# A change to a kernel

A Trainium2 kernel in raw Bass. Each change is traced through the code before it is run; then its result is given, and at the end why.

## The inputs

The reference program's inputs, by name, type and shape:

~~~text
L0_attn_x: float32 [2, 1024, 512]
L0_attn_wq: float32 [512, 512]
L0_attn_bq: float32 [512]
L0_attn_wk: float32 [512, 512]
L0_attn_bk: float32 [512]
L0_attn_wv: float32 [512, 512]
L0_attn_bv: float32 [512]
L0_attn_wo: float32 [512, 512]
L0_attn_bo: float32 [512]
L0_ffn_W_router: float32 [512, 8]
L0_ffn_W_gate: float32 [512, 1376]
L0_ffn_W_up: float32 [512, 1376]
L0_ffn_W_down: float32 [1376, 512]
L0_ffn_sA_gate: float32 [512, 8]
L0_ffn_sB_gate: float32 [8, 1376]
L0_ffn_sA_up: float32 [512, 8]
L0_ffn_sB_up: float32 [8, 1376]
L0_ffn_sA_down: float32 [1376, 8]
L0_ffn_sB_down: float32 [8, 512]
L0_ffn_A_gate: float32 [8, 512, 8]
L0_ffn_B_gate: float32 [8, 8, 1376]
L0_ffn_A_up: float32 [8, 512, 8]
L0_ffn_B_up: float32 [8, 8, 1376]
L0_ffn_A_down: float32 [8, 1376, 8]
L0_ffn_B_down: float32 [8, 8, 512]
L0_ffn_expert_bias: float32 [8]
~~~

## The kernel

This version passes the check below. Parts that the changes do not touch are left out, as marked.

~~~python
import math
from contextlib import ExitStack
import concourse.bass as bass
from concourse import mybir
ALU = mybir.AluOpType
ACT = mybir.ActivationFunctionType
F32 = mybir.dt.float32
F32R = mybir.dt.float32r
P = 128
BATCH, SEQ, D = 2, 1024, 512
TOK = BATCH * SEQ
KD = D // P
TILES = TOK // P
TB = SEQ // P
GT = 4
GN = GT * P
GROUPS = TOK // GN
GB = GROUPS // BATCH
HEADS, DK = 16, 32
HC = P // DK
LO = DK // 2
E, R = 8, 8
TOP_K = 2
ER = E * R
DFF = 1376
FC = -(-DFF // P)
NZ = 2 * ER + 2 * R + E
NV = D + NZ
VA = 3 * P
AUG = DK + 1
UPW = 2 * KD * P
UPB = 2 * 2 * P
UPC = UPW + UPB
DNR = ER + 2 * R
DNC = D + DNR
SH = ER
SL = ER + R
SH2 = 96
EPS_LN, EPS = 1e-5, 1e-8
RSCALE = 1.0 / R
STAGE2_LOADS = 9
WO_PART = {TILES - KD + k: k for k in range(KD)}
ROUTE_STEPS = 10
INPUTS = {
# ... lines 45 to 49 left out
def program(nc, dram, out, scr_x, scr_z, scr_att):
    ctx = ExitStack()
    with ctx:
        def sem(name):
            return ctx.enter_context(nc.semaphore(name))
        def sb(name, shape, dt=F32):
            return ctx.enter_context(nc.sbuf_tensor(name, shape, dt))
# ... lines 57 to 60 left out
        kvacc = sb("kvacc", [P, BATCH, KD, AUG])
# ... lines 62 to 66 left out
        place = [-(-nc.sbuf_base // 32) * 32]
        def at(name, shape, dt=F32):
            size = 4 * math.prod(shape[1:])
            t = nc.alloc_sbuf_tensor_at(name, shape, dt, offset=place[0])
            place[0] += -(-size // 32) * 32
            assert place[0] <= nc.sbuf_usable_end, (name, place[0])
            return t
        up_at = place[0]
        up_raw = at("up_raw", [P, FC, UPC])
        base = place[0]
        LATE = -(-2 * KD * D // UPC)
        place[0] = up_at + 4 * (FC - LATE) * UPC
# ... lines 79 to 81 left out
        place[0] = base
# ... lines 83 to 86 left out
        wq_l = at("wq_l", [P, KD, D], F32R)
        qexp = at("qexp", [P, 2, GN])
        den = qexp[:, 0, :]
        m_l_at = place[0]
        m_l = at("m_l", [P, BATCH, KD, D], F32R)
        hrow = at("hrow", [P, P], F32R)
        place[0] = m_l_at + 4 * (2 * KD * D + D)
        qf_at = place[0]
        qf = at("qf", [P, KD, GN])
        qn_h = at("qn_h", [P, KD, GN], F32R)
        qn_l = at("qn_l", [P, KD, GN], F32R)
        end_at = place[0]
        kcur = at("kcur", [P, KD, DK])
        rr = at("rr", [P, GN], F32R)
        x3r = at("x3r", [P, GT, D])
        hcol = at("hcol", [P, KD, DK])
        hcol_at = place[0] - 4 * KD * DK
        place[0] = m_l_at
        w_raw = at("w_raw", [P, 2, KD, D])
        raw_end = place[0]
        place[0] = end_at
        hmask = at("hmask", [P, HC])
        hrow_raw = at("hrow_raw", [P, P])
        bdn_raw = at("bdn_raw", [P, 2, D])
        bv_b = at("bv_b", [P, KD, DK])
        assert place[0] <= hcol_at
        place[0] = base
        wk_h = at("wk_h", [P, KD, D], F32R)
        wk_l = at("wk_l", [P, KD, D], F32R)
# ... lines 116 to 125 left out
        place[0] = raw_end
        kexp = at("kexp", [P, D])
        assert place[0] <= qf_at
        place[0] = qf_at
# ... lines 130 to 135 left out
        place[0] = stage2_at
# ... lines 137 to 163 left out
        place[0] = base
        x4 = at("x4", [P, 2, GT, 2, KD, P], F32R)
        assert place[0] <= wq_at
        up_h = at("up_h", [P, 2, UPC], F32R)
        up_l = at("up_l", [P, 2, UPW], F32R)
# ... lines 169 to 173 left out
        place[0] = max(place[0], qf_at)
# ... lines 175 to 184 left out
        bank = [ctx.enter_context(nc.psum_tensor(f"bank{i}", [P, 512], F32)) for i in range(2)]
        pair = ctx.enter_context(nc.psum_tensor("bank23", [P, 2, 512], F32))
        bank += [pair[:, 0, :], pair[:, 1, :]]
        bank += [ctx.enter_context(nc.psum_tensor(f"bank{i}", [P, 512], F32)) for i in range(4, 8)]
# ... lines 189 to 192 left out
        ps_q, ps_den, ps_exp, ps_att = [bank[0], bank[1]], bank[2], bank[2:6], [bank[6], bank[7]]
# ... lines 194 to 225 left out
        kvacc_done = sem("kvacc_done")
# ... lines 227 to 239 left out
        s2_in = sem("s2_in")
# ... lines 241 to 243 left out
        kvm_done = sem("kvm_done")
# ... lines 245 to 264 left out
        kcur_done = sem("kcur_done")
        den_ready = sem("den_ready")
# ... lines 267 to 271 left out
        qnh_done = sem("qnh_done")
        qnl_done = sem("qnl_done")
        att_ready = sem("att_ready")
        x3r_in = [sem(f"x3r_in{j}") for j in range(GT)]
        xbo_done = sem("xbo_done")
        att_done = sem("att_done")
        att_out = sem("att_out")
        x4_in = sem("x4_in")
        z4_in = sem("z4_in")
        res_in = sem("res_in")
        uph_done = sem("uph_done")
        upl_done = sem("upl_done")
        dnh_done = sem("dnh_done")
        dnl_done = sem("dnl_done")
        g_ready = sem("g_ready")
        u_ready = sem("u_ready")
        silu_done = sem("silu_done")
        h_done = sem("h_done")
        hidh_done = sem("hidh_done")
        hidl_done = sem("hidl_done")
        d_done = sem("d_done")
        wcur_done = sem("wcur_done")
        wexp_ready = sem("wexp_ready")
        wexp_done = sem("wexp_done")
        zw_done = sem("zw_done")
# ... lines 297 to 300 left out
        kvb_done = sem("kvb_done")
        bdn_done = sem("bdn_done")
        out_done = sem("out_done")
        def wait(eng, s, value):
            if not isinstance(value, int) or value > 0:
                eng.wait_ge(s, value)
        def tiles(eng, body):
            body(0, 0, 0)
            body(1, 0, 1)
            with eng.Fori(0, TILES // 2 - 3) as p:
                body(2 * p + 2, p + 1, 0)
                body(2 * p + 3, p + 1, 1)
            for t in range(TILES - 4, TILES):
                body(t, t // 2, t % 2)
        def behind(t, n):
            return not isinstance(t, int) or t >= n
        def ahead(t, n):
            return not isinstance(t, int) or t + n < TILES
        block = ctx.enter_context(nc.Block())
        @block.sync
        def _(sp):
            def load_x(t, s):
                sp.dma_start(xin[:, s, :], dram["x"][bass.ds(t * P, P), :]).then_inc(xin_in[s], 16)
            load_x(0, 0)
            sp.dma_start(ident[:], dram["ident"]).then_inc(ident_in, 16)
# ... lines 326 to 331 left out
            def x3_load(g):
                sp.dma_start(x3[:].rearrange("p t i k n -> p t (i k n)").bitcast(F32), scr_x[:, bass.ds(g * GT, GT)]
                             ).then_inc(x3_in, 16)
            def store_z(t):
                sp.wait_ge(zt_done, t + 1)
                sp.dma_start(scr_z[:, bass.ds(t, 1)], zt[:].rearrange("p (o k) n -> p o (k n)", o=1).bitcast(F32)
                             ).then_inc(scr_zd, 16)
            def stage1(t, s, more=True):
                if more:
                    sp.wait_ge(ln_done, t + 2)
                    load_x(t + 3, 1 - s)
                sp.wait_ge(xtl_done, t + 1)
                sp.dma_start(scr_x[:, bass.ds(t, 1)], xt[:, s:s + 1].rearrange("p o i k n -> p o (i k n)").bitcast(F32)
                             ).then_inc(scr_xd[s], 16)
# ... lines 346 to 353 left out
            def load_ffn(c):
                sp.dma_start(up_raw[:, bass.ds(c, 1)], dram["ffn_up"][:, bass.ds(c, 1)]).then_inc(up_in, 16)
                sp.dma_start(dn_raw[:, bass.ds(c, 1)], dram["ffn_dn"][:, bass.ds(c, 1)]).then_inc(dn_in, 16)
# ... lines 357 to 374 left out
            def x4_load(g):
                sp.dma_start(x4[:, bass.ds(g % 2, 1)].rearrange("p o t i k n -> p (o t) (i k n)").bitcast(F32),
                             scr_x[:, bass.ds(g * GT, GT)]).then_inc(x4_in, 16)
            def z4_load(g):
                sp.dma_start(z4[:].rearrange("p t k n -> p t (k n)").bitcast(F32), scr_z[:, bass.ds(g * GT, GT)]
                             ).then_inc(z4_in, 16)
            def x3r_load(t, s):
                sp.dma_start(x3r[:, s, :], dram["x"][bass.ds(t * P, P), :]).then_inc(x3r_in[s], 16)
            def att_store(g, more):
                for j in range(GT):
                    t = g * GT + j
                    sp.wait_ge(att_done, t + 1)
                    sp.dma_start(scr_att[bass.ds(t * P, P), :], x3r[:, j, :]).then_inc(att_out, 16)
                if more:
                    sp.wait_ge(att_out, 16 * GT * (g + 1))
                    for j in range(GT):
                        x3r_load((g + 1) * GT + j, j)
# ... lines 392 to 410 left out
            def res_load(g):
                sp.dma_start(res[:], scr_att[bass.ds(g * GN, GN), :].rearrange("(j p) n -> p j n", p=P)).then_inc(res_in, 16)
            def store(g):
                for j in range(GT):
                    sp.wait_ge(o_done, g * GT + j + 1)
                    sp.dma_start(out[bass.ds((g * GT + j) * P, P), :], res[:, j, :]).then_inc(out_done, 16)
# ... lines 417 to 429 left out
        def _(pool):
# ... lines 431 to 435 left out
            nc.gpsimd.memset(mhalf[:], -0.5).then_inc(vare_done, 1)
            pool.wait_ge(vare_done, 1)
            def rstd_of(t):
                pool.wait_ge(ln_stats, t + 1)
                nc.gpsimd.tensor_tensor(vare[:], mv[:, 1:2], epsln[:], ALU.add).then_inc(vare_done, 1)
                pool.wait_ge(vare_done, t + 2)
                nc.gpsimd.tensor_tensor(rstd[:], vare[:], mhalf[:], ALU.pow).then_inc(ln_rstd, 1)
            tt = nc.gpsimd.tensor_tensor
            def links(t):
                done = 0
                def link(ins):
                    nonlocal done
                    done += 1
                    ins.then_inc(route_step, 1)
                    pool.wait_ge(route_step, t * ROUTE_STEPS + done)
                return link
            def route(t):
                link = links(t)
                pool.wait_ge(rexp_done, t + 1)
                tt(rden1[:], rexp[:], one[:].to_broadcast([P, E]), ALU.add).then_inc(rden1_done, 1)
                pool.wait_ge(ahead_done, t + 1)
                link(tt(eq[:], eq[:], earlier[:], ALU.mult))
                link(tt(gt[:], gt[:], eq[:], ALU.add))
                for h in (4, 2):
                    link(tt(gt[:, :, 0:h], gt[:, :, 0:h], gt[:, :, h:2 * h], ALU.add))
                tt(rank[:], gt[:, :, 0], gt[:, :, 1], ALU.add).then_inc(rank_done, 1)
                pool.wait_ge(sel_done, t + 1)
                link(tt(ssum[:, 0:4], sel[:, 0:4], sel[:, 4:8], ALU.add))
                link(tt(ssum[:, 0:2], ssum[:, 0:2], ssum[:, 2:4], ALU.add))
                link(tt(ssum[:, 0:1], ssum[:, 0:1], ssum[:, 1:2], ALU.add))
                link(tt(ssum[:, 0:1], ssum[:, 0:1], eps[:], ALU.add))
                link(tt(ssum[:, 0:1], ssum[:, 0:1], lora_rank[:], ALU.mult))
                link(tt(ssum[:, 0:1], ssum[:, 0:1], minus[:], ALU.pow))
                tt(wtok[:, bass.ds(t, 1), :].rearrange("p o e -> p (o e)"), sel[:], ssum[:, 0:1].to_broadcast([P, E]),
                   ALU.mult).then_inc(route_done, 1)
            rstd_of(0)
            for dst, name in ((bk_b, "bk"), (eb_b, "ebias")):
                pool.dma_start(dst[:], dram[name].to_broadcast([P, dst.shape[1]])).then_inc(consts_in, 16)
            pool.dma_start(earlier[:].rearrange("p a b -> p (a b)"),
                           dram["earlier"].rearrange("o a b -> o (a b)").to_broadcast([P, E * E])).then_inc(consts_in, 16)
            pool.dma_start(bq_c[:], dram["bq"]).then_inc(consts_in, 16)
            rstd_of(1)
            with pool.Fori(0, TILES - 2) as t:
                rstd_of(t + 2)
                route(t)
            route(TILES - 2)
            route(TILES - 1)
            def key_sums(g):
                wait(pool, den_ready, g)
                sums = kvacc[:, bass.ds(g // GB, 1), :, DK:AUG].rearrange("p o k n -> p (o k) n")
                tt(kcur[:], hcol[:], sums.to_broadcast([P, KD, DK]), ALU.mult).then_inc(kcur_done, 1)
            def residual(g):
                for j in range(GT):
                    pool.wait_ge(x3r_in[j], 16 * (g + 1))
                    nc.gpsimd.tensor_tensor(x3r[:, j, :], x3r[:, j, :], bo_b[:], ALU.add).then_inc(xbo_done, 1)
            pool.wait_ge(bdn_done, 1)
            pool.wait_ge(kvacc_done, TILES // 2 + 1)
            def normalised_lo(g):
                for c in range(KD):
                    pool.wait_ge(qnh_done, g * KD + c + 1)
                    tt(qn_l[:, c, :], qf[:, c, :], qn_h[:, c, :].bitcast(F32), ALU.subtract).then_inc(qnl_done, 1)
            pool.wait_ge(s2_in, 16 * STAGE2_LOADS)
            key_sums(0)
            normalised_lo(0)
            residual(0)
            with pool.Fori(1, GROUPS) as g:
                key_sums(g)
                normalised_lo(g)
                residual(g)
        @block.scalar
        def _(act):
            def round_to(dst, src):
                return nc.scalar.activation(dst, src, ACT.Copy)
            def shared_cols(st):
                return st[:, :, 1, SH:].rearrange("p a (b c) -> p a b c", c=32)[:, :, :, 0:R]
            def tokens_hi(t, s, uses):
                act.wait_ge(xt_ready, t + 1)
                wait(act, scr_xd[s], 16 * uses)
                round_to(xt_h[:, s].rearrange("p k n -> p (k n)"), ps_xt[:]).then_inc(xth_done, 1)
            def lora_hi(t):
                act.wait_ge(zf_done, t + 1)
                round_to(zst[:, :, :, 0:ER], zf[:].unsqueeze(2).to_broadcast([P, 2, 2, ER]))
                round_to(shared_cols(zst), zs[:].unsqueeze(2).to_broadcast([P, 2, 2, R])).then_inc(zhi_done, 1)
            def lora_out(t):
                act.wait_ge(zt_ready, t + 1)
                act.wait_ge(scr_zd, 16 * (t + 1))
                round_to(zt[:].rearrange("p k n -> p (k n)"), ps_zt[:]).then_inc(zt_done, 1)
            def stage1(t, half, s):
# ... lines 524 to 526 left out
                if isinstance(t, int) and t in WO_PART:
                    k = WO_PART[t]
                    act.wait_ge(s2_in, 16 * STAGE2_LOADS)
                    round_to(wo_h[:, k], w_raw[:, 0, k]).then_inc(woh_done, 1)
                act.wait_ge(kb_done, t + 1)
                nc.scalar.activation(krelu[:], kb[:], ACT.Relu, scale=-1.0).then_inc(krelu_done, 1)
                act.wait_ge(krelu_done, t + 1)
                wait(act, kf_done, t)
                nc.scalar.activation(kexp[:], krelu[:], ACT.Exp, scale=-1.0).then_inc(kexp_done, 1)
                if ahead(t, 1) and not first:
# ... lines 537 to 558 left out
            def kvt_hi(b):
                act.wait_ge(kvt_ready, b + 1)
                wait(act, m_ready, b * KD)
                round_to(kvt_h[:].rearrange("p k n -> p (k n)"), ps_kvt[:]).then_inc(kvt_h_done, 1)
            def m_hi(b, cs):
                for c in cs:
                    act.wait_ge(m_ready, b * KD + c + 1)
                    round_to(m_h[:, b, c], ps_m[b][c][:]).then_inc(m_h_done, 1)
# ... lines 567 to 573 left out
            def queries(g, cs=range(KD)):
                for c in cs:
                    n = g * KD + c
                    act.wait_ge(q_ready, n + 1)
                    wait(act, q_done, n - 1)
                    nc.scalar.activation(qexp[:, c % 2, :], ps_q[c % 2][:], ACT.Relu, scale=-1.0,
                                         bias=nbq[:, c:c + 1]).then_inc(qrelu_done, 1)
                    act.wait_ge(qrelu_done, n + 1)
                    nc.scalar.activation(qexp[:, c % 2, :], qexp[:, c % 2, :], ACT.Exp, scale=-1.0).then_inc(qexp_done, 1)
            def normalised(g, more=True):
                act.wait_ge(rden_done, g + 1)
                round_to(rr[:], den).then_inc(rrh_done, 1)
                wait(act, att_ready, g * GT)
                for c in range(KD):
                    if c == 2 and more:
                        queries(g + 1, (0,))
                    act.wait_ge(qn_done, g * KD + c + 1)
                    round_to(qn_h[:, c, :], qf[:, c, :]).then_inc(qnh_done, 1)
            def split_up(c, s, through):
                act.wait_ge(u_ready, through + 1)
                round_to(up_h[:, s, :], up_raw[:, bass.ds(c, 1), :].rearrange("p o n -> p (o n)")).then_inc(uph_done, 1)
# ... lines 595 to 618 left out
            def split_dn(c, s, through):
                act.wait_ge(d_done, through + 1)
                round_to(dn_h[:, s, :], dn_raw[:, bass.ds(c, 1), :].rearrange("p o n -> p (o n)")).then_inc(dnh_done, 1)
            def chunk(n, c, s, first=False, last=False, before=None):
                start = isinstance(n, int) and n == 0
                if not last and not start:
                    split_up(c + 1, 1 - s, n)
                if before is not None:
                    lora_down_hi(before)
                if not start:
                    split_dn(c, s, n if first else n - 1)
                    act.wait_ge(h_done, n + 1)
                act.wait_ge(g_ready, n + 1)
                nc.scalar.activation(silu[:], ps_g[:], ACT.Silu).then_inc(silu_done, 1)
                if start:
                    act.wait_ge(att_done, TILES)
                    split_dn(c, s, 0)
                act.wait_ge(h_done, n + 2)
                round_to(hid_h[:, s, :], hf[:]).then_inc(hidh_done, 1)
                if last:
                    split_up(0, 0, n + 1)
            def lora_down_hi(g):
                act.wait_ge(zw_done, g + 1)
                round_to(zd1[0:ER, :], zw[0:ER, :])
                round_to(zd2[0:DNR, :], zw[0:DNR, :]).then_inc(zdh_done, 1)
            def weights_out(g):
                act.wait_ge(wexp_ready, g + 1)
                round_to(wexp[:], ps_t[:]).then_inc(wexp_done, 1)
            def group(g, before=None):
                n = g * FC
                chunk(n, 0, 0, first=True, before=before)
                chunk(n + 1, 1, 1)
                weights_out(g)
                with act.Fori(0, (FC - 3) // 2) as i:
                    chunk(n + 2 * i + 2, 2 * i + 2, 0)
                    chunk(n + 2 * i + 3, 2 * i + 3, 1)
                chunk(n + FC - 1, FC - 1, 0, last=True)
# ... lines 656 to 665 left out
        def _(dve):
            def sub(dst, a, b):
                return nc.vector.tensor_tensor(dst, a, b.bitcast(F32), ALU.subtract)
            def stats_of(t, s, uses):
                dve.wait_ge(xin_in[s], 16 * (uses + 1))
                nc.vector.bn_stats(stats[:], xin[:, s, :]).then_inc(bn_done, 1)
                dve.wait_ge(bn_done, t + 1)
                wait(dve, ln_done, t)
                nc.vector.memset(spare[:], 0.0)
                nc.vector.bn_aggr(mv[:], stats[:]).then_inc(ln_stats, 1)
            def normalise(t, s):
                dve.wait_ge(ln_rstd, t + 1)
                wait(dve, xt_ready, t)
                nc.vector.tensor_scalar(xn[:], xin[:, s, :], mv[:, 0:1], rstd[:], ALU.subtract, ALU.mult
                                        ).then_inc(ln_done, 1)
            def tokens_lo(t, s):
                dve.wait_ge(xth_done, t + 1)
                sub(xt_l[:, s].rearrange("p k n -> p (k n)"), ps_xt[:], xt_h[:, s].rearrange("p k n -> p (k n)")
                    ).then_inc(xtl_done, 1)
            def key_values(t, pair):
                dve.wait_ge(kv_ready, t + 1)
                acc = kvacc[:, bass.ds(pair // (TB // 2), 1)].rearrange("p o k n -> p (o k n)")
                nc.vector.tensor_tensor(acc, acc, ps_kv[:, 0:KD * AUG], ALU.add).then_inc(kvacc_done, 1)
                dve.wait_ge(kvacc_done, pair + 2)
            def stack_lo(st, zf_, zs_):
                sub(st[:, :, 0, ER:2 * ER], zf_[:], st[:, :, 0, 0:ER])
                return sub(st[:, :, 1, SL:SL + R], zs_[:], st[:, :, 1, SH:SH + R])
            def compare(t):
                dve.wait_ge(rden1_done, t + 1)
                nc.vector.reciprocal(score[:], rden1[:]).then_inc(score_done, 1)
                dve.wait_ge(score_done, 2 * t + 1)
                nc.vector.tensor_tensor(biased[:], score[:], eb_b[:], ALU.add).then_inc(score_done, 1)
                dve.wait_ge(score_done, 2 * t + 2)
                other = biased[:].unsqueeze(1).to_broadcast([P, E, E])
                own = biased[:].unsqueeze(2).to_broadcast([P, E, E])
                nc.vector.tensor_tensor(gt[:], other, own, ALU.is_gt)
                nc.vector.tensor_tensor(eq[:], other, own, ALU.is_equal).then_inc(ahead_done, 1)
            def select(t):
                dve.wait_ge(rank_done, t + 1)
                nc.vector.scalar_tensor_tensor(sel[:], rank[:], float(TOP_K), score[:], ALU.is_lt, ALU.mult
                                               ).then_inc(sel_done, 1)
            def lora_weighted(t, s):
                dve.wait_ge(route_done, t + 1)
                nc.vector.tensor_scalar(zs[:], zraw[:, s, 2 * ER:2 * ER + 2 * R].rearrange("p (a r) -> p a r", a=2),
                                        RSCALE, None, ALU.mult)
                weight = wtok[:, bass.ds(t, 1), :].unsqueeze(3).to_broadcast([P, 1, E, R])
                for a in range(2):
                    last = nc.vector.tensor_tensor(
                        zf[:, a:a + 1].rearrange("p a (e r) -> p a e r", e=E),
                        zraw[:, s, a * ER:(a + 1) * ER].rearrange("p (a e r) -> p a e r", a=1, e=E), weight, ALU.mult)
                last.then_inc(zf_done, 1)
            def lora_lo(t):
                dve.wait_ge(zf_done, t + 1)
                dve.wait_ge(zhi_done, t + 1)
                stack_lo(zst, zf, zs).then_inc(zst_done, 1)
# ... lines 721 to 754 left out
            for k in range(KD):
                dve.wait_ge(wseth_done, k + 1)
                sub(wk_l[:, k], w_raw[:, 0, k], wk_h[:, k]).then_inc(wsetl_done, 1)
                if k == 0:
                    tokens_lo(0, 0)
            stats_of(1, 1, 0)
            for k in range(KD):
                dve.wait_ge(wseth_done, KD + k + 1)
                sub(wv_l[:, k], w_raw[:, 1, k], wv_h[:, k]).then_inc(wsetl_done, 1)
                if k == 1:
                    normalise(1, 1)
            dve.wait_ge(wseth_done, 2 * KD + 1)
            sub(a_l, a_raw[:], a_h).then_inc(wsetl_done, 1)
            dve.sem_inc(kvacc_done, 1)
            dve.wait_ge(consts_in, 64)
            def heads_of(b):
                for c in range(KD):
                    nc.vector.scalar_tensor_tensor(kvb[:, c, :], bv_b[:, c, :], kvacc[:, b, c, DK:AUG],
                                                   kvacc[:, b, c, 0:DK], ALU.mult, ALU.add).then_inc(kvb_done, 1)
                dve.wait_ge(kvb_done, (b + 1) * KD)
                nc.vector.tensor_tensor(kvm[:, b].rearrange("p k (h n) -> p k h n", n=DK),
                                        kvb[:].unsqueeze(2).to_broadcast([P, KD, HC, DK]),
                                        hmask[:].unsqueeze(1).unsqueeze(3).to_broadcast([P, KD, HC, DK]), ALU.mult).then_inc(kvm_done, 1)
            nc.vector.tensor_scalar(nbq[:], bq_c[:], -1.0, None, ALU.mult).then_inc(nbq_done, 1)
            tiles(dve, stage1)
            def kvt_lo(b):
                dve.wait_ge(kvt_h_done, b + 1)
                sub(kvt_l[:].rearrange("p k n -> p (k n)"), ps_kvt[:], kvt_h[:].rearrange("p k n -> p (k n)")
                    ).then_inc(kvt_l_done, 1)
            def m_lo(b, cs):
                for c in cs:
                    dve.wait_ge(m_h_done, b * KD + c + 1)
                    sub(m_l[:, b, c], ps_m[b][c][:], m_h[:, b, c]).then_inc(m_l_done, 1)
            def queries(g, cs=range(KD)):
                for c in cs:
                    n = g * KD + c
                    dve.wait_ge(qrelu_done, n + 1)
                    wait(dve, qnl_done, n - KD + 1)
                    nc.vector.tensor_scalar(qf[:, c, :], ps_q[c % 2][:], bq_c[:, c:c + 1], 0.0, ALU.add, ALU.max
                                            ).then_inc(qmax_done, 1)
                    dve.wait_ge(qmax_done, n + 1)
                    dve.wait_ge(qexp_done, n + 1)
                    nc.vector.tensor_tensor(qf[:, c, :], qf[:, c, :], qexp[:, c % 2, :], ALU.add).then_inc(q_done, 1)
            def attention(g, js, banks=ps_att):
                for j in js:
                    t = g * GT + j
                    dve.wait_ge(att_ready, t + 1)
                    dve.wait_ge(xbo_done, t + 1)
                    nc.vector.tensor_tensor(x3r[:, j, :], x3r[:, j, :], banks[j % 2][:], ALU.add
                                            ).then_inc(att_done, 1)
            def group(g, first=False, then=None):
                if not first:
                    queries(g, (1, 2, 3))
                    attention(g - 1, (0, 1))
                if then is not None:
                    then()
                dve.wait_ge(den_ready, g + 1)
                nc.vector.tensor_scalar(den, ps_den[:], EPS, None, ALU.add).then_inc(dene_done, 1)
                dve.wait_ge(dene_done, g + 1)
                nc.vector.reciprocal(den, den).then_inc(rden_done, 1)
                dve.wait_ge(rden_done, g + 1)
                dve.wait_ge(rrh_done, g + 1)
                nc.vector.scalar_tensor_tensor(rr[:], rr[:].bitcast(F32), lomask[:], den, ALU.mult, ALU.add
                                               ).then_inc(rr_done, 1)
                if first:
                    dve.wait_ge(scr_zd, 16 * (TILES + 1))
                else:
                    attention(g - 1, (2, 3))
                def scaled(c):
                    dve.wait_ge(exp_ready, g * KD + c + 1)
                    nc.vector.tensor_tensor(qf[:, c, :], qf[:, c, :], ps_exp[c][:], ALU.mult).then_inc(qn_done, 1)
                for c in range(KD):
                    if c == 2 and first:
                        m_lo(1, (2, 3))
                    if c == 3 and then is None:
                        queries(g + 1, (0,))
                    scaled(c)
            kvt_lo(0)
            key_values(TILES - 1, TILES // 2 - 1)
            for k in range(KD):
                dve.wait_ge(wqh_done, k + 1)
                sub(wq_l[:, k], w_raw[:, 1, k], wq_h[:, k]).then_inc(wql_done, 1)
            m_lo(0, (0, 1))
            heads_of(1)
            queries(0, (0,))
            m_lo(0, (2, 3))
            compare(TILES - 1)
            select(TILES - 1)
            kvt_lo(1)
            queries(0, (1,))
            lora_weighted(TILES - 1, (TILES - 1) % 2)
            lora_lo(TILES - 1)
            dve.wait_ge(bdnh_done, 1)
            sub(bdn[0:SH2, 1], bdn_raw[0:SH2, 1], bdn[0:SH2, 1]).then_inc(bdnl_done, 1)
            queries(0, (2, 3))
            dve.wait_ge(bdn_done, 1)
            m_lo(1, (0, 1))
            group(0, first=True)
            with dve.Fori(1, GROUPS - 1) as g:
                group(g)
            def split_up(c, s, nth):
                raw = up_raw[:, bass.ds(c, 1), :].rearrange("p o n -> p (o n)")
                dve.wait_ge(uph_done, nth)
                sub(up_l[:, s, :], raw[:, 0:UPW], up_h[:, s, 0:UPW])
                for r0, r1 in ((0, ER), (SH2, P)):
                    rows = up_h[r0:r1, s, UPW:].rearrange("p (a b n) -> p a b n", a=2, b=2)[:, :, 1]
                    last = sub(rows, raw[r0:r1, UPW:].rearrange("p (a b n) -> p a b n", a=2, b=2)[:, :, 1], rows)
                last.then_inc(upl_done, 1)
            def split_dn(c, s, nth):
                dve.wait_ge(dnh_done, nth)
                sub(dn_l[:, s, :], dn_raw[:, bass.ds(c, 1), :].rearrange("p o n -> p (o n)"), dn_h[:, s, :]
                    ).then_inc(dnl_done, 1)
            def chunk(n, c, s, last=False, due=None):
                start = isinstance(n, int) and n == 0
                if not last and not start:
                    split_up(c + 1, 1 - s, n + 2)
                split_dn(c, s, n + 1)
                if due is not None:
                    due()
                dve.wait_ge(silu_done, n + 2)
                dve.wait_ge(u_ready, n + 2)
                dve.wait_ge(hidl_done, n + 1)
                nc.vector.tensor_tensor(hf[:], ps_u[:], silu[:], ALU.mult).then_inc(h_done, 1)
                dve.wait_ge(h_done, n + 2)
                dve.wait_ge(hidh_done, n + 2)
                sub(hid_l[:, s, :], hf[:], hid_h[:, s, :]).then_inc(hidl_done, 1)
                if last:
                    split_up(0, 0, n + 2)
            def weights_of(g):
                nc.vector.tensor_copy(wcur[:, :, 0:ER].rearrange("p j (e r) -> p j e r", e=E),
                                      wtok[:, bass.ds(g * GT, GT), :].unsqueeze(3).to_broadcast([P, GT, E, R])
                                      ).then_inc(wcur_done, 1)
            def lora_down_weighted(g):
                dve.wait_ge(zd_ready, g + 1)
                dve.wait_ge(wexp_done, g + 1)
                nc.vector.tensor_tensor(zw[0:DNR, :], ps_zd[0:DNR, :], wexp[0:DNR, :], ALU.mult).then_inc(zw_done, 1)
            def lora_down_lo(g):
                dve.wait_ge(zdh_done, g + 1)
                sub(zd1[ER:2 * ER, :], zw[0:ER, :], zd1[0:ER, :])
                sub(zd2[SH2:SH2 + R, :], zw[SH:SH + R, :], zd2[SH:SH + R, :]).then_inc(zdl_done, 1)
            def results(g):
                dve.wait_ge(res_in, 16 * (g + 1))
                for j in range(GT):
                    dve.wait_ge(o_ready, g * GT + j + 1)
                    nc.vector.tensor_tensor(res[:, j, :], res[:, j, :], ps_out[j][:], ALU.add).then_inc(o_done, 1)
            def late_group(g, before=None):
                n = g * FC
                if before is not None:
                    lora_down_weighted(before)
                chunk(n, 0, 0, due=None if before is None else lambda: lora_down_lo(before))
                if before is None:
                    dve.wait_ge(att_out, 16 * TILES)
                    nc.vector.memset(wcur[:, :, ER:], RSCALE)
                    nc.vector.memset(zd2[:].bitcast(F32), 0.0).then_inc(late_clear, 1)
                    dve.wait_ge(late_clear, 1)
                weights_of(g)
                chunk(n + 1, 1, 1, due=None if before is None else lambda: results(before))
                with dve.Fori(0, (FC - 3) // 2) as i:
                    chunk(n + 2 * i + 2, 2 * i + 2, 0)
                    chunk(n + 2 * i + 3, 2 * i + 3, 1)
                chunk(n + FC - 1, FC - 1, 0, last=True)
            group(GROUPS - 1, then=lambda: split_up(0, 0, 1))
            split_up(1, 1, 2)
            dve.sem_inc(h_done, 1)
            dve.sem_inc(hidl_done, 1)
            attention(GROUPS - 1, range(GT), ps_q)
            dve.wait_ge(att_done, TILES)
            late_group(0)
            with dve.Fori(1, GROUPS) as g:
                late_group(g, before=g - 1)
            lora_down_weighted(GROUPS - 1)
            lora_down_lo(GROUPS - 1)
            results(GROUPS - 1)
        @block.tensor
        def _(pe):
            def product(dst, lhs, rhs, start, stop, **kw):
                (lh, ll), (rh, rl) = lhs, rhs
                nc.tensor.matmul(dst, lh, rh, start=start, stop=False, **kw)
                nc.tensor.matmul(dst, lh, rl, start=False, stop=False, **kw)
                return nc.tensor.matmul(dst, ll, rh, start=False, stop=stop, **kw)
            def tile_of(dst, s, wh, wl, split_before=None):
                for k in range(KD):
                    if split_before is not None:
                        pe.wait_ge(wsetl_done, split_before + k + 1)
                    last = product(dst, (xt_h[:, s, k, :], xt_l[:, s, k, :]), (wh[:, k, :], wl[:, k, :]),
                                   k == 0, k == KD - 1)
                return last
            def transpose_tokens(t):
                pe.wait_ge(ln_done, t + 1)
                wait(pe, xtl_done, t)
                for k in range(KD):
                    last = nc.tensor.transpose(ps_xt[:, k * P:(k + 1) * P], xn[:, k * P:(k + 1) * P], ident[:])
                last.then_inc(xt_ready, 1)
            def keys_by_values(t, pair, s):
                pe.wait_ge(kf_done, t + 1)
                pe.wait_ge(vf_done, t + 1)
                if s == 0:
                    pe.wait_ge(kvacc_done, pair + 1)
                for c in range(KD):
                    for h in range(HC):
                        col = c * P + h * DK
                        last = nc.tensor.matmul(ps_kv[h * DK:(h + 1) * DK, c * AUG:(c + 1) * AUG],
                                                kf[:, s, col:col + DK], vf[:, s, c, h, :],
                                                start=(s == 0 and c == 0), stop=(s == 1), skip_group_check=True)
                last.then_inc(kv_ready, 1)
            def lora_transposed(t):
                pe.wait_ge(zst_done, t + 1)
                for k in range(4):
                    last = nc.tensor.transpose(ps_zt[:, k * P:(k + 1) * P], zst[:, k // 2, k % 2, :].bitcast(F32), ident[:])
                last.then_inc(zt_ready, 1)
            def stage1(t, half, s):
                first = isinstance(t, int) and t == 0
                pe.wait_ge(xtl_done, t + 1)
                wait(pe, kb_done, t)
                tile_of(ps_k[:], s, wk_h, wk_l, split_before=0 if first else None).then_inc(k_ready, 1)
                if ahead(t, 1) and not first:
                    transpose_tokens(t + 1)
                wait(pe, va_done, t)
                tile_of(ps_va, s, va_h[:, :, 0:VA], va_l[:, :, 0:VA], split_before=KD if first else None
                        ).then_inc(va_ready, 1)
                if behind(t, 2):
                    lora_transposed(t - 2)
                if first:
                    transpose_tokens(1)
                wait(pe, vf_done, t)
                if first:
                    pe.wait_ge(wsetl_done, 2 * KD + 1)
# ... lines 982 to 986 left out
            def keep_busy(dst, n):
                for _ in range(n):
                    nc.tensor.matmul(dst[:, 0:P], ident[:], ident[:], start=True, stop=True)
# ... lines 990 to 994 left out
            def kv_transposed(b):
                pe.wait_ge(kvm_done, b + 1)
                wait(pe, kvt_l_done, b)
                for c in range(KD):
                    last = nc.tensor.transpose(ps_kvt[:, c * P:(c + 1) * P], kvm[:, b, c, :], ident[:])
                last.then_inc(kvt_ready, 1)
            def m_of(b, cs):
                pe.wait_ge(kvt_l_done, b + 1)
                pe.wait_ge(wol_done, KD)
                for c in cs:
                    if b == 0:
                        wait(pe, m_l_done, c - 1)
                    product(ps_m[b][c][:], (kvt_h[:, c, :], kvt_l[:, c, :]), (wo_h[:, c, :], wo_l[:, c, :]),
                            True, True).then_inc(m_ready, 1)
            kv_transposed(0)
            keys_by_values(TILES - 1, TILES // 2 - 1, 1)
            lora_transposed(TILES - 2)
            def queries(g, cs=range(KD), first=False):
                if 0 in cs:
                    pe.wait_ge(x3_in, 16 * (g + 1))
                for c in cs:
                    wait(pe, qmax_done, g * KD + c - 1)
                    for k in range(KD):
                        if first:
                            pe.wait_ge(wql_done, k + 1)
                        cols = slice(c * P, (c + 1) * P)
                        rhs = (x3[:, :, 0, k, :], x3[:, :, 1, k, :])
                        last = product(ps_q[c % 2][:], (wq_h[:, k, cols], wq_l[:, k, cols]), rhs,
                                       k == 0, k == KD - 1)
                    last.then_inc(q_ready, 1)
            def denominators(g):
                pe.wait_ge(kcur_done, g + 1)
                wait(pe, qn_done, (g - 1) * KD + 1 if isinstance(g, int) else g * KD - KD + 1)
                pe.wait_ge(q_done, (g + 1) * KD)
                wait(pe, rden_done, g)
                for c in range(KD):
                    last = nc.tensor.matmul(ps_den[c * DK:(c + 1) * DK, :], kcur[:, c, :], qf[:, c, :], start=True, stop=True)
                last.then_inc(den_ready, 1)
            def expand(g):
                pe.wait_ge(rr_done, g + 1)
                wait(pe, qn_done, g * KD)
                for c in range(KD):
                    strip = slice(c * DK, (c + 1) * DK)
                    nc.tensor.matmul(ps_exp[c][:], hrow[strip, :], rr[strip, :], start=True, stop=True).then_inc(exp_ready, 1)
            def attention(g, js, banks=ps_att):
                pe.wait_ge(qnl_done, (g + 1) * KD)
                for j in js:
                    t = g * GT + j
                    if j >= 2:
                        pe.wait_ge(att_done, t - 1)
                    for c in range(KD):
                        rhs = [m[:, bass.ds(g // GB, 1), c, :].rearrange("p o n -> p (o n)") for m in (m_h, m_l)]
                        cols = slice(j * P, (j + 1) * P)
                        last = product(banks[j % 2][:], (qn_h[:, c, cols], qn_l[:, c, cols]), rhs, c == 0, c == KD - 1)
                    last.then_inc(att_ready, 1)
# ... lines 1050 to 1063 left out
            pe.wait_ge(hrow_done, 1)
            expand(0)
            queries(1, (0,))
            pe.wait_ge(m_l_done, BATCH * KD)
            def group3(g, more=True):
                queries(g, (1, 2, 3))
                attention(g - 1, (0, 1))
                denominators(g)
                attention(g - 1, (2, 3))
                expand(g)
                if more:
                    queries(g + 1, (0,))
            with pe.Fori(1, GROUPS - 1) as g:
                group3(g)
            def gate_or_up(g, n, s, a, first=False):
                pe.wait_ge(upl_done, n + 1)
                dst, free, ready = ((ps_g, silu_done, g_ready), (ps_u, h_done, u_ready))[a]
                if isinstance(n, int) and n == 0:
                    free, n = ((qn_done, GROUPS * KD - 1), (att_done, TILES - GT - 2))[a]
                if first:
                    pe.wait_ge(x4_in, 16 * (g + 1))
                pe.wait_ge(free, n + 1)
                for k in range(KD):
                    cols = slice((a * KD + k) * P, (a * KD + k + 1) * P)
                    rhs = [x4[:, bass.ds(g % 2, 1), :, i, k, :].rearrange("p o t n -> p (o t) n") for i in range(2)]
                    product(dst[:], (up_h[:, s, cols], up_l[:, s, cols]), rhs, k == 0, False)
                if first:
                    pe.wait_ge(z4_in, 16 * (g + 1))
                for b in range(2):
                    col = UPW + (a * 2 + b) * P
                    last = nc.tensor.matmul(dst[:], up_h[:, s, col:col + P], z4[:, :, a * 2 + b, :],
                                            start=False, stop=(b == 1))
                last.then_inc(ready, 1)
            def gate_up(g, n, s):
                gate_or_up(g, n, s, 0)
                gate_or_up(g, n, s, 1)
            def down(g, n, s, first=False, last=False):
                def lora_down(first, last):
                    for i, (h, w) in enumerate(((hid_h, dn_h), (hid_h, dn_l), (hid_l, dn_h))):
                        d = nc.tensor.matmul(ps_zd[0:DNR, :], w[:, s, D:], h[:, s, :], start=(first and i == 0),
                                             stop=(last and i == 2), skip_group_check=True)
                    return d
                pe.wait_ge(dnl_done, n + 1)
                pe.wait_ge(hidl_done, n + 2)
                if first:
                    wait(pe, o_done, g * GT)
                if last:
                    lora_down(first, last).then_inc(zd_ready, 1)
# ... lines 1112 to 1119 left out
            def weights_transposed(g):
                pe.wait_ge(wcur_done, g + 1)
                for j in range(GT):
                    last = nc.tensor.transpose(ps_t[:, j * P:(j + 1) * P], wcur[:, j, :], ident[:])
                last.then_inc(wexp_ready, 1)
            def lora_add(g):
                pe.wait_ge(zdl_done, g + 1)
                for j in range(GT):
                    cols = slice(j * P, (j + 1) * P)
                    nc.tensor.matmul(ps_out[j][:], zd1[:, cols], bdn[:, 0, :], start=False, stop=False,
                                     skip_group_check=True)
                    nc.tensor.matmul(ps_out[j][:], zd2[:, cols], bdn[:, 1, :], start=False, stop=True,
                                     skip_group_check=True).then_inc(o_ready, 1)
            def group(g, before=None):
                n = g * FC
                if before is None:
                    gate_or_up(g, n, 0, 1, first=True)
                    gate_or_up(g, n, 0, 0)
                    attention(GROUPS - 1, range(GT), ps_q)
                    pe.wait_ge(att_done, TILES)
                else:
                    gate_or_up(g, n, 0, 0, first=True)
                    gate_or_up(g, n, 0, 1)
                    lora_add(before)
                gate_or_up(g, n + 1, 1, 0)
                gate_or_up(g, n + 1, 1, 1)
                weights_transposed(g)
                down(g, n, 0, first=True)
                with pe.Fori(0, (FC - 3) // 2) as i:
                    gate_up(g, n + 2 * i + 2, 0)
                    down(g, n + 2 * i + 1, 1)
                    gate_up(g, n + 2 * i + 3, 1)
                    down(g, n + 2 * i + 2, 0)
                gate_up(g, n + FC - 1, 0)
                down(g, n + FC - 2, 1)
                down(g, n + FC - 1, 0, last=True)
# ... lines 1156 to 1161 left out
def kernel(**inputs):
# ... lines 1163 to 1168 left out
    def chunked(w):
        return np.ascontiguousarray(w.reshape(-1, P, w.shape[1]).transpose(1, 0, 2))
    def padded(w, rows, cols):
        full = np.zeros((rows, cols), f32)
        full[:w.shape[0], :w.shape[1]] = w
        return full
    def experts_in(a):
        return a.transpose(1, 0, 2).reshape(a.shape[1], ER)
    def experts_out(b):
        return b.reshape(ER, b.shape[2])
    def blocks(b, shared):
        full = np.zeros((P, 2, b.shape[1]), f32)
        full[0:ER, 0] = full[ER:2 * ER, 0] = full[0:ER, 1] = b
        full[SH:SH + R, 1] = full[SL:SL + R, 1] = full[SH2:SH2 + R, 1] = shared
        return full
# ... lines 1184 to 1218 left out
    for name, shape in INPUTS.items():
        feeds[f"in_{name}"] = np.ascontiguousarray(arrays[name])
        assert feeds[f"in_{name}"].shape == shape
        dram[name] = nc.dram_tensor(f"in_{name}", shape, F32, kind="ExternalInput").ap()
    out = nc.dram_tensor("out_0", (TOK, D), F32, kind="ExternalOutput").ap()
    scr_x = nc.dram_tensor("scr_x", (P, TILES, 2 * KD * P), F32, kind="Internal").ap()
    scr_z = nc.dram_tensor("scr_z", (P, TILES, 4 * P), F32, kind="Internal").ap()
    scr_att = nc.dram_tensor("scr_att", (TOK, D), F32, kind="Internal").ap()
# ... lines 1227 to 1230 left out
~~~

## The check

Each version is built for the chip and then run in the instruction-level simulator with its race detector on. The run must end, and the outputs must be finite and agree with the reference within bounds. A version can fail by a data race, a semaphore race, a deadlock, NaN or inf, wrong values, a read of memory that it has not written, or a refusal by the build. The simulator fills memory that was never written with NaN and refuses most reads of bytes that still belong to an earlier tile.

## Change 1, to the kernel above

~~~diff
--- before.py
+++ after.py
@@ -96,7 +96,7 @@
         qn_h = at("qn_h", [P, KD, GN], F32R)
         qn_l = at("qn_l", [P, KD, GN], F32R)
         end_at = place[0]
-        kcur = at("kcur", [P, KD, DK])
+        kcur = at("kcur", [P, BATCH, KD, DK])
         rr = at("rr", [P, GN], F32R)
         x3r = at("x3r", [P, GT, D])
         hcol = at("hcol", [P, KD, DK])
@@ -281,6 +281,7 @@
         res_in = sem("res_in")
         uph_done = sem("uph_done")
         upl_done = sem("upl_done")
+        upb_done = sem("upb_done")
         dnh_done = sem("dnh_done")
         dnl_done = sem("dnl_done")
         g_ready = sem("g_ready")
@@ -478,28 +479,25 @@
             with pool.Fori(0, TILES - 2) as t:
                 rstd_of(t + 2)
                 route(t)
+            def key_sums(b):
+                pool.wait_ge(kvacc_done, (b + 1) * TB // 2 + 1)
+                tt(kcur[:, b], hcol[:], kvacc[:, b, :, DK:AUG].to_broadcast([P, KD, DK]), ALU.mult).then_inc(kcur_done, 1)
+            pool.wait_ge(s2_in, 16 * STAGE2_LOADS)
+            key_sums(0)
             route(TILES - 2)
             route(TILES - 1)
-            def key_sums(g):
-                wait(pool, den_ready, g)
-                sums = kvacc[:, bass.ds(g // GB, 1), :, DK:AUG].rearrange("p o k n -> p (o k) n")
-                tt(kcur[:], hcol[:], sums.to_broadcast([P, KD, DK]), ALU.mult).then_inc(kcur_done, 1)
+            key_sums(1)
             def residual(g):
                 for j in range(GT):
                     pool.wait_ge(x3r_in[j], 16 * (g + 1))
                     nc.gpsimd.tensor_tensor(x3r[:, j, :], x3r[:, j, :], bo_b[:], ALU.add).then_inc(xbo_done, 1)
-            pool.wait_ge(bdn_done, 1)
-            pool.wait_ge(kvacc_done, TILES // 2 + 1)
             def normalised_lo(g):
                 for c in range(KD):
                     pool.wait_ge(qnh_done, g * KD + c + 1)
                     tt(qn_l[:, c, :], qf[:, c, :], qn_h[:, c, :].bitcast(F32), ALU.subtract).then_inc(qnl_done, 1)
-            pool.wait_ge(s2_in, 16 * STAGE2_LOADS)
-            key_sums(0)
             normalised_lo(0)
             residual(0)
             with pool.Fori(1, GROUPS) as g:
-                key_sums(g)
                 normalised_lo(g)
                 residual(g)
         @block.scalar
@@ -802,12 +800,26 @@
                     dve.wait_ge(xbo_done, t + 1)
                     nc.vector.tensor_tensor(x3r[:, j, :], x3r[:, j, :], banks[j % 2][:], ALU.add
                                             ).then_inc(att_done, 1)
-            def group(g, first=False, then=None):
+            def up_rows(c):
+                return up_raw[:, bass.ds(c, 1), :].rearrange("p o n -> p (o n)")
+            def split_up_w(c, s, nth):
+                dve.wait_ge(uph_done, nth)
+                return sub(up_l[:, s, :], up_rows(c)[:, 0:UPW], up_h[:, s, 0:UPW])
+            def split_up_b(c, s):
+                for r0, r1 in ((0, ER), (SH2, P)):
+                    rows = up_h[r0:r1, s, UPW:].rearrange("p (a b n) -> p a b n", a=2, b=2)[:, :, 1]
+                    last = sub(rows, up_rows(c)[r0:r1, UPW:].rearrange("p (a b n) -> p a b n", a=2, b=2)[:, :, 1], rows)
+                return last
+            def split_up(c, s, nth):
+                split_up_w(c, s, nth)
+                split_up_b(c, s).then_inc(upl_done, 1)
+            def group(g, first=False, last=False):
                 if not first:
                     queries(g, (1, 2, 3))
-                    attention(g - 1, (0, 1))
-                if then is not None:
-                    then()
+                    attention(g - 1, (0,))
+                    if last:
+                        split_up_w(0, 0, 1).then_inc(upl_done, 1)
+                    attention(g - 1, (1,))
                 dve.wait_ge(den_ready, g + 1)
                 nc.vector.tensor_scalar(den, ps_den[:], EPS, None, ALU.add).then_inc(dene_done, 1)
                 dve.wait_ge(dene_done, g + 1)
@@ -820,13 +832,15 @@
                     dve.wait_ge(scr_zd, 16 * (TILES + 1))
                 else:
                     attention(g - 1, (2, 3))
+                if last:
+                    split_up_b(0, 0).then_inc(upb_done, 1)
                 def scaled(c):
                     dve.wait_ge(exp_ready, g * KD + c + 1)
                     nc.vector.tensor_tensor(qf[:, c, :], qf[:, c, :], ps_exp[c][:], ALU.mult).then_inc(qn_done, 1)
                 for c in range(KD):
                     if c == 2 and first:
                         m_lo(1, (2, 3))
-                    if c == 3 and then is None:
+                    if c == 3 and not last:
                         queries(g + 1, (0,))
                     scaled(c)
             kvt_lo(0)
@@ -852,14 +866,6 @@
             group(0, first=True)
             with dve.Fori(1, GROUPS - 1) as g:
                 group(g)
-            def split_up(c, s, nth):
-                raw = up_raw[:, bass.ds(c, 1), :].rearrange("p o n -> p (o n)")
-                dve.wait_ge(uph_done, nth)
-                sub(up_l[:, s, :], raw[:, 0:UPW], up_h[:, s, 0:UPW])
-                for r0, r1 in ((0, ER), (SH2, P)):
-                    rows = up_h[r0:r1, s, UPW:].rearrange("p (a b n) -> p a b n", a=2, b=2)[:, :, 1]
-                    last = sub(rows, raw[r0:r1, UPW:].rearrange("p (a b n) -> p a b n", a=2, b=2)[:, :, 1], rows)
-                last.then_inc(upl_done, 1)
             def split_dn(c, s, nth):
                 dve.wait_ge(dnh_done, nth)
                 sub(dn_l[:, s, :], dn_raw[:, bass.ds(c, 1), :].rearrange("p o n -> p (o n)"), dn_h[:, s, :]
@@ -913,7 +919,7 @@
                     chunk(n + 2 * i + 2, 2 * i + 2, 0)
                     chunk(n + 2 * i + 3, 2 * i + 3, 1)
                 chunk(n + FC - 1, FC - 1, 0, last=True)
-            group(GROUPS - 1, then=lambda: split_up(0, 0, 1))
+            group(GROUPS - 1, last=True)
             split_up(1, 1, 2)
             dve.sem_inc(h_done, 1)
             dve.sem_inc(hidl_done, 1)
@@ -1023,12 +1029,12 @@
                                        k == 0, k == KD - 1)
                     last.then_inc(q_ready, 1)
             def denominators(g):
-                pe.wait_ge(kcur_done, g + 1)
+                pe.wait_ge(kcur_done, g // GB + 1)
                 wait(pe, qn_done, (g - 1) * KD + 1 if isinstance(g, int) else g * KD - KD + 1)
                 pe.wait_ge(q_done, (g + 1) * KD)
                 wait(pe, rden_done, g)
                 for c in range(KD):
-                    last = nc.tensor.matmul(ps_den[c * DK:(c + 1) * DK, :], kcur[:, c, :], qf[:, c, :], start=True, stop=True)
+                    last = nc.tensor.matmul(ps_den[c * DK:(c + 1) * DK, :], kcur[:, g // GB, c, :], qf[:, c, :], start=True, stop=True)
                 last.then_inc(den_ready, 1)
             def expand(g):
                 pe.wait_ge(rr_done, g + 1)
@@ -1073,7 +1079,7 @@
                 expand(g)
                 if more:
                     queries(g + 1, (0,))
-            with pe.Fori(1, GROUPS - 1) as g:
+            for g in range(1, GROUPS - 1):
                 group3(g)
             def gate_or_up(g, n, s, a, first=False):
                 pe.wait_ge(upl_done, n + 1)
@@ -1089,6 +1095,7 @@
                     product(dst[:], (up_h[:, s, cols], up_l[:, s, cols]), rhs, k == 0, False)
                 if first:
                     pe.wait_ge(z4_in, 16 * (g + 1))
+                    pe.wait_ge(upb_done, 1)
                 for b in range(2):
                     col = UPW + (a * 2 + b) * P
                     last = nc.tensor.matmul(dst[:], up_h[:, s, col:col + P], z4[:, :, a * 2 + b, :],
~~~

### Trace

1. Hunks in order.
 - `kcur` grows from `[P, KD, DK]` to `[P, BATCH, KD, DK]`, so `rr`, `x3r` and `hcol` move up.
 - `upb_done` is a new semaphore.
 - Pool: `key_sums(b)` now runs once per batch, with b=0 before `route(TILES - 2)` and b=1 after `route(TILES - 1)`. The waits on `bdn_done` and on `kvacc_done` at `TILES // 2 + 1` go, and so do the per-group calls.
 - DVE: `split_up` is cut into `split_up_w` and `split_up_b`, and the last group places them separately, with increments of `upl_done` and `upb_done`.
 - PE: `denominators` waits `kcur_done` at `g // GB + 1` and reads `kcur[:, g // GB, c, :]`; the `group3` loop is unrolled in Python; `gate_or_up` with `first` waits `upb_done`.

2. Layout from `end_at`, in bytes per partition.
 - `kcur` is 2·4·32·4 = 1024 bytes: batch 0 at 0..512 and batch 1 at 512..1024. `rr` is 1024..3072, `x3r` 3072..11264, and `hcol` starts at 11264.
 - The code then sets `place[0] = end_at` again and lays down `hmask` (16 bytes, slot 0..32), `hrow_raw` (32..544), `bdn_raw` (544..4640) and `bv_b` (4640..5152). The assertion `place[0] <= hcol_at` holds, 5152 against 11264.
 - So `kcur[:, 0]` lies over all of `hmask` and most of `hrow_raw`. `kcur[:, 1]` lies over the tail of `hrow_raw` and over `bdn_raw[:, 0, 0:120]`. Safety depends on when Pool writes `kcur`.

3. Are the new Pool operands legal and written first? `kvacc[:, b, :, DK:AUG]` is [P, 4, 1], broadcast to [P, 4, 32], all SBUF, so Pool may read it. For b=0 the wait is `kvacc_done` ≥ 1·8//2+1 = 5: the opening `sem_inc` gives 1 and pairs 0..3 give 4, which completes batch 0. For b=1 the wait is 9, which covers all 8 pairs. The sums are therefore final when read. `hcol` sits outside the raw buffers; which loads feed `s2_in` is left out.

4. When may `key_sums(0)` write? Pool runs `Fori(0, TILES - 2)`, that is t = 0..13, ending with `route(13)`, which waits `sel_done` ≥ 14. Then come `s2_in` ≥ 144 and `kvacc_done` ≥ 5. ACT already needs `s2_in` ≥ 144 at tile 12, since `WO_PART` maps 12 to 0, so that wait is not a late one. The write can therefore start around tile 14.

5. Who still reads bytes 0..512 after that? DVE's `heads_of(b)` ends with a `tensor_tensor` that takes `hmask[:].unsqueeze(1).unsqueeze(3)`. The call `heads_of(1)` stands after `tiles(dve, stage1)`, after `key_values(TILES - 1, ...)`, after the four `wql_done` splits and after `m_lo(0, (0, 1))`. So it reads `hmask` well after `kvacc_done` could reach 5.
 Does anything hold Pool back until that read? Before the change, `pool.wait_ge(bdn_done, 1)` stood ahead of every `key_sums`. DVE issues `heads_of(1)` before its own share of `bdn`, so the wait came late. The change removes it, and nothing in `key_sums(0)` replaces it. `sel_done` ≥ 14 comes from `select(13)`, which precedes `heads_of(1)`.

6. Could the write at least be ordered before the read, leaving a wrong value rather than a race? DVE never waits `kcur_done`; only PE's `denominators` does. A possible indirect path is Pool's later `route_done` for tile 14, which DVE awaits in `lora_weighted(14)` if that call lies in the omitted part of `stage1`. The Trainium skill's GPSIMD reference says consecutive Pool instructions are not a barrier between the Q7 cores and that a Pool instruction which reads partitions a different core wrote in the preceding one needs a wait on the producer's completion semaphore. Whether `route_done` orders the two accesses rests on that left-out call. If they are taken as ordered, the mask for batch 1 holds products of `hcol` and key sums, and the values are wrong.

7. The same question for `hrow_raw` and `bdn_raw`. `hrow` shares its address with `kexp`: `w_raw` and `m_l` both take 16384 bytes from `m_l_at`, and `kexp` starts at `raw_end`. The conversion from `hrow_raw` therefore belongs after the last `kexp`, later than `key_sums(0)` may write 32..512. The converting line is left out.
 `key_sums(1)` follows `route(15)`, so it needs `select(15)`, which DVE issues after `heads_of(1)`; `hmask` is then finished with. But it writes 544..1024, the start of `bdn_raw`. DVE's printed `bdn` step, waiting `bdnh_done`, comes after `select(15)` and reads `bdn_raw[0:SH2, 1]`, which starts at 2592, so that one does not overlap. The converter of `bdn_raw[:, 0]` is left out, and the wait that ordered it, `bdn_done`, is gone.

8. `rr`, `x3r`: `rr` at 1024..3072 lies over `bdn_raw`, but ACT writes it after `rden_done`, from `group(0)`, which DVE enters after `bdn_done`. That closes. The wait guarding the first `x3r` loads is left out.

9. PE side. With GROUPS = 4 and GB = 2, `kcur_done` is awaited at 1, 1, 2, 2 for g = 0..3, and two increments exist. For unrolled g=1 the integer branch gives `qn_done` ≥ 1, the same as g·KD−KD+1. Indices `g // GB` are plain integers. No hang arises here.

10. Split of `up`. `split_up_w` waits `uph_done` ≥ 1 and raises `upl_done` to 1, which admits PE's first `gate_or_up`; its k loop reads only `up_h[..0:UPW]` and `up_l`. `split_up_b` edits `up_h[.., UPW:]` in place, and PE reads those columns after `upb_done` ≥ 1. The second `gate_or_up` follows on the same PE queue. `split_up_b` awaits nothing that PE produces after the gate. These close. The ACT line behind the first `uph_done` is left out.

11. Weighing. The fault met first is `key_sums(0)` writing `kcur[:, 0]` over `hmask`, which `heads_of(1)` has yet to read, with the removed `bdn_done` wait as the lost order. The `hrow_raw` and `bdn_raw` overlaps are further cases of the same loss. Corrupted values would follow too, but the race detector should object to the unordered Pool write and DVE read before any comparison of outputs. The forecast is a data race.

Verdict before the run: it fails with a data race (chance of passing: 4 in 100).

### Result

The version failed with a data race.

~~~text
RaceCondition: Single-core race (core 0)
WRITE(kcur_62) without proper synchronization with prior op READ(hmask_67) which is DVE instruction #283, but this WRITE is only synchronized with DVE instructions through #276.
Prior Instruction I-1624 : DVE TensorTensor wait:S[kvb_done]>=4 out=[dt.float32@kvm_82_set:[[1024, 128], [1, 512]]] in=[dt.float32@kvb_set:[[128, 128], [32, 4], [0, 4], [1, 32]], dt.float32@hmask_67_set:[[4, 128], [0, 4], [1, 4], [0, 32]]] op=AluOpType.mult  update:S[kvm_done]++1
Current Instruction I-618 :  PL TensorTensor wait:S[kvacc_done]>=5 out=[dt.float32@kcur_62_set:[[256, 128], [1, 128]]] in=[dt.float32@hcol_65_set:[[128, 128], [1, 128]], dt.float32@kvacc_set+32:[[264, 128], [33, 4], [0, 32]]] op=AluOpType.mult  update:S[kcur_done]++1
~~~

## Trying a fix

Step 5 found it: I-618, `key_sums(0)`, waits `kvacc_done` at 5 and writes `kcur_62`, synchronized only through DVE #276; I-1624, DVE #283, reads `hmask_67`. Waiting before `route(TILES - 2)` could block `heads_of(1)`, so `kcur` needs bytes clear of all raw buffers.

~~~diff
--- before.py
+++ after.py
@@ -97,7 +97,7 @@
         qn_l = at("qn_l", [P, KD, GN], F32R)
         end_at = place[0]
-        kcur = at("kcur", [P, BATCH, KD, DK])
         rr = at("rr", [P, GN], F32R)
         x3r = at("x3r", [P, GT, D])
+        kcur = at("kcur", [P, BATCH, KD, DK])
         hcol = at("hcol", [P, KD, DK])
         hcol_at = place[0] - 4 * KD * DK
~~~

From `end_at`, `rr` takes 0 to 2048, `x3r` 2048 to 10240 and `kcur` 10240 to 11264. The raw buffers end at 5152, so both `key_sums` calls clear them; `hcol` and the total stay put. `rr` now covers `hmask`, but follows `bdn_done` through `rden_done`. The risks are a left-out stage 1 tensor in the gap and the left-out guard of the first `x3r` loads; neither is likely. Chance of passing: 77 in 100.

The patched version passed the check.

The run confirms the new place: `kcur` at 10240..11264 clears the raw buffers, so the patch cures the fault and gives up no part of the change. "Step 5 found it" is loose on the reader: a wait for 4 on `kvb_done` is `heads_of(0)`, not step 5's `heads_of(1)`. The patched version was not run on a chip. The forecast's "neither is likely" guessed at left-out lines. It also passed over `hrow_raw`: `rr` at 0 to 2048 now covers all of it. The line that reads `hrow_raw` and the line that raises `bdn_done` are left out, so only the passing run speaks for that order.

## Why change 1 failed

A write to shared bytes must be ordered behind every earlier reader of them; the rule comes from the message and the code. Before the change, the place after `route(TILES - 1)`, whose `select(TILES - 1)` follows `heads_of(1)`, protected `hmask`. `pool.wait_ge(bdn_done, 1)` stood there too, but the line that raises `bdn_done` is left out, so what that wait added is inferred. A chip could be harmed too (not run): nothing printed stops the write from landing before `heads_of(0)` or `heads_of(1)` reads `hmask`, and that read would then take products of `hcol` and key sums for the mask. The Trainium skill's architecture overview calls unsynchronised access between engines a real hazard.

The trace in hindsight. Step 5 decided it, with the layout of step 2.

Step 11 is false on the pair: "The fault met first is `key_sums(0)` writing `kcur[:, 0]` over `hmask`, which `heads_of(1)` has yet to read". The message shows `kvb_done` ≥ 4, which is (0+1)·4, hence `heads_of(0)`; `heads_of(1)` would wait for 8. The call of `heads_of(0)` is left out. Step 11 also names only "the removed `bdn_done` wait as the lost order". By step 7's own argument, a Pool write after `route(15)` comes behind `heads_of(1)`, so the move ahead of it lost an order too.

In step 7 the write of `key_sums(1)` starts at 512, as step 2 has it, and not at 544. The doubts of step 7 over `hrow_raw` and `bdn_raw` rest on left-out converters. The failing run does not test them, and in the patched version `kcur` overlaps neither. The left-out wait behind `x3r` in step 8 is not shown by the failing message; the patched version still relies on it.

To carry over. When a write into a buffer that shares its address with others is moved earlier or loses a wait, list every earlier access to the overlapped bytes, on each engine and by DMA, and show that the remaining waits and program order put the write behind all of them, not merely that the write's own inputs are ready.
